# DLRM tower: one-hot lookups accumulate in the idle gram PSUM banks, transposes keep their own banks and counters, PE warm-up matmuls, re-interleaved step order

A Trainium2 kernel in raw Bass, reviewed for correctness before it was run.

## The reference

~~~python
import numpy as np
import jax
import jax.numpy as jnp
def _softmax(x, axis=-1):
    return jax.nn.softmax(x, axis=axis)
def _gelu(x):
    return jax.nn.gelu(x, approximate=True)
def _silu(x):
    return jax.nn.silu(x)
def _sigmoid(x):
    return jax.nn.sigmoid(x)
def _layernorm(x, axis=-1, eps=1e-05):
    m = jnp.mean(x, axis=axis, keepdims=True)
    v = jnp.var(x, axis=axis, keepdims=True)
    return (x - m) / jnp.sqrt(v + eps)
def _scatter_add(tgt, idx, src, axis=0):
    return tgt.at[idx].add(src)
def _segment_sum(src, seg, n):
    return jax.ops.segment_sum(src, seg, n)
kernel_name = 'mk_dlrm_tower_d1_rec_r8_eea472'
def setup_inputs(seed: int=0):
    np.random.seed(seed)
    _w = jnp.asarray
    def _rec_inputs():
        import jax
        import jax.numpy as jnp
        _tk = jax.random.key(seed)
        ids = jnp.stack([jax.random.randint(jax.random.fold_in(_tk, 200 + f), (512,), 0, v, jnp.int32) for f, v in enumerate([125000, 1000, 1000, 1000, 1250, 1000, 12500, 1000, 12500, 1250, 1250, 1250, 12500, 12500, 12500, 12500, 1000, 1250, 1000, 1000, 1000, 12500, 1000, 12500, 1250, 1250])], axis=1)
        tbl_0 = 0.05 * jax.random.normal(jax.random.fold_in(_tk, 500 + 0), (125000, 128), jnp.float32)
        tbl_1 = 0.05 * jax.random.normal(jax.random.fold_in(_tk, 500 + 1), (1000, 128), jnp.float32)
        tbl_2 = 0.05 * jax.random.normal(jax.random.fold_in(_tk, 500 + 2), (1000, 128), jnp.float32)
        tbl_3 = 0.05 * jax.random.normal(jax.random.fold_in(_tk, 500 + 3), (1000, 128), jnp.float32)
        tbl_4 = 0.05 * jax.random.normal(jax.random.fold_in(_tk, 500 + 4), (1250, 128), jnp.float32)
        tbl_5 = 0.05 * jax.random.normal(jax.random.fold_in(_tk, 500 + 5), (1000, 128), jnp.float32)
        tbl_6 = 0.05 * jax.random.normal(jax.random.fold_in(_tk, 500 + 6), (12500, 128), jnp.float32)
        tbl_7 = 0.05 * jax.random.normal(jax.random.fold_in(_tk, 500 + 7), (1000, 128), jnp.float32)
        tbl_8 = 0.05 * jax.random.normal(jax.random.fold_in(_tk, 500 + 8), (12500, 128), jnp.float32)
        tbl_9 = 0.05 * jax.random.normal(jax.random.fold_in(_tk, 500 + 9), (1250, 128), jnp.float32)
        tbl_10 = 0.05 * jax.random.normal(jax.random.fold_in(_tk, 500 + 10), (1250, 128), jnp.float32)
        tbl_11 = 0.05 * jax.random.normal(jax.random.fold_in(_tk, 500 + 11), (1250, 128), jnp.float32)
        tbl_12 = 0.05 * jax.random.normal(jax.random.fold_in(_tk, 500 + 12), (12500, 128), jnp.float32)
        tbl_13 = 0.05 * jax.random.normal(jax.random.fold_in(_tk, 500 + 13), (12500, 128), jnp.float32)
        tbl_14 = 0.05 * jax.random.normal(jax.random.fold_in(_tk, 500 + 14), (12500, 128), jnp.float32)
        tbl_15 = 0.05 * jax.random.normal(jax.random.fold_in(_tk, 500 + 15), (12500, 128), jnp.float32)
        tbl_16 = 0.05 * jax.random.normal(jax.random.fold_in(_tk, 500 + 16), (1000, 128), jnp.float32)
        tbl_17 = 0.05 * jax.random.normal(jax.random.fold_in(_tk, 500 + 17), (1250, 128), jnp.float32)
        tbl_18 = 0.05 * jax.random.normal(jax.random.fold_in(_tk, 500 + 18), (1000, 128), jnp.float32)
        tbl_19 = 0.05 * jax.random.normal(jax.random.fold_in(_tk, 500 + 19), (1000, 128), jnp.float32)
        tbl_20 = 0.05 * jax.random.normal(jax.random.fold_in(_tk, 500 + 20), (1000, 128), jnp.float32)
        tbl_21 = 0.05 * jax.random.normal(jax.random.fold_in(_tk, 500 + 21), (12500, 128), jnp.float32)
        tbl_22 = 0.05 * jax.random.normal(jax.random.fold_in(_tk, 500 + 22), (1000, 128), jnp.float32)
        tbl_23 = 0.05 * jax.random.normal(jax.random.fold_in(_tk, 500 + 23), (12500, 128), jnp.float32)
        tbl_24 = 0.05 * jax.random.normal(jax.random.fold_in(_tk, 500 + 24), (1250, 128), jnp.float32)
        tbl_25 = 0.05 * jax.random.normal(jax.random.fold_in(_tk, 500 + 25), (1250, 128), jnp.float32)
        _rk = jax.random.fold_in(_tk, 7)
        r_bottom_output = -0.000520686 + 1.00062 * jax.random.normal(jax.random.fold_in(_rk, 101), (512, 128), jnp.float32)
        W_top1 = 0.0456912 * jax.random.normal(jax.random.fold_in(_tk, 801), (479, 512), jnp.float32)
        W_top2 = 0.0441942 * jax.random.normal(jax.random.fold_in(_tk, 802), (512, 256), jnp.float32)
        W_top3 = 0.0625 * jax.random.normal(jax.random.fold_in(_tk, 803), (256, 1), jnp.float32)
        b_top1 = jnp.zeros((512,), jnp.float32)
        b_top2 = jnp.zeros((256,), jnp.float32)
        return (r_bottom_output, ids, tbl_0, tbl_1, tbl_2, tbl_3, tbl_4, tbl_5, tbl_6, tbl_7, tbl_8, tbl_9, tbl_10, tbl_11, tbl_12, tbl_13, tbl_14, tbl_15, tbl_16, tbl_17, tbl_18, tbl_19, tbl_20, tbl_21, tbl_22, tbl_23, tbl_24, tbl_25, W_top1, b_top1, W_top2, b_top2, W_top3)
    r_bottom_output, ids, tbl_0, tbl_1, tbl_2, tbl_3, tbl_4, tbl_5, tbl_6, tbl_7, tbl_8, tbl_9, tbl_10, tbl_11, tbl_12, tbl_13, tbl_14, tbl_15, tbl_16, tbl_17, tbl_18, tbl_19, tbl_20, tbl_21, tbl_22, tbl_23, tbl_24, tbl_25, W_top1, b_top1, W_top2, b_top2, W_top3 = _rec_inputs()
    def _L0_rec_setup():
        import jax, jax.numpy as jnp
        import numpy as np
        NUM_FEATURES = 27
        _TRIU_I, _TRIU_J = np.triu_indices(NUM_FEATURES, k=1)
        key = jax.random.key(seed)
        k1, k2 = jax.random.split(key)
        bottom_output = jax.random.normal(k1, (2048, 128), dtype=jnp.float32)
        embeddings = jax.random.normal(k2, (2048, 26, 128), dtype=jnp.float32)
        return {'bottom_output': bottom_output, 'embeddings': embeddings}
    _L0_rec_all = _L0_rec_setup()
    _L0_rec_in = {k: v for k, v in _L0_rec_all.items() if k in ()}
    del _L0_rec_all
    return {'r_bottom_output': r_bottom_output, 'ids': ids, 'tbl_0': tbl_0, 'tbl_1': tbl_1, 'tbl_2': tbl_2, 'tbl_3': tbl_3, 'tbl_4': tbl_4, 'tbl_5': tbl_5, 'tbl_6': tbl_6, 'tbl_7': tbl_7, 'tbl_8': tbl_8, 'tbl_9': tbl_9, 'tbl_10': tbl_10, 'tbl_11': tbl_11, 'tbl_12': tbl_12, 'tbl_13': tbl_13, 'tbl_14': tbl_14, 'tbl_15': tbl_15, 'tbl_16': tbl_16, 'tbl_17': tbl_17, 'tbl_18': tbl_18, 'tbl_19': tbl_19, 'tbl_20': tbl_20, 'tbl_21': tbl_21, 'tbl_22': tbl_22, 'tbl_23': tbl_23, 'tbl_24': tbl_24, 'tbl_25': tbl_25, 'W_top1': W_top1, 'b_top1': b_top1, 'W_top2': W_top2, 'b_top2': b_top2, 'W_top3': W_top3}
def reference(r_bottom_output, ids, tbl_0, tbl_1, tbl_2, tbl_3, tbl_4, tbl_5, tbl_6, tbl_7, tbl_8, tbl_9, tbl_10, tbl_11, tbl_12, tbl_13, tbl_14, tbl_15, tbl_16, tbl_17, tbl_18, tbl_19, tbl_20, tbl_21, tbl_22, tbl_23, tbl_24, tbl_25, W_top1, b_top1, W_top2, b_top2, W_top3):
    import jax
    import jax.numpy as jnp
    def _L0_rec_ref(bottom_output, embeddings):
        import jax, jax.numpy as jnp
        import numpy as np
        NUM_FEATURES = 27
        _TRIU_I, _TRIU_J = np.triu_indices(NUM_FEATURES, k=1)
        all_emb = jnp.concatenate([bottom_output[:, None, :], embeddings], axis=1)
        gram = jnp.einsum('bfd,bgd->bfg', all_emb, all_emb)
        return gram[:, _TRIU_I, _TRIU_J]
    e = jnp.stack([tbl_0[ids[:, 0]], tbl_1[ids[:, 1]], tbl_2[ids[:, 2]], tbl_3[ids[:, 3]], tbl_4[ids[:, 4]], tbl_5[ids[:, 5]], tbl_6[ids[:, 6]], tbl_7[ids[:, 7]], tbl_8[ids[:, 8]], tbl_9[ids[:, 9]], tbl_10[ids[:, 10]], tbl_11[ids[:, 11]], tbl_12[ids[:, 12]], tbl_13[ids[:, 13]], tbl_14[ids[:, 14]], tbl_15[ids[:, 15]], tbl_16[ids[:, 16]], tbl_17[ids[:, 17]], tbl_18[ids[:, 18]], tbl_19[ids[:, 19]], tbl_20[ids[:, 20]], tbl_21[ids[:, 21]], tbl_22[ids[:, 22]], tbl_23[ids[:, 23]], tbl_24[ids[:, 24]], tbl_25[ids[:, 25]]], axis=1)
    z = _L0_rec_ref(r_bottom_output, e)
    z = z.reshape(z.shape[0], -1)
    h = jnp.concatenate([z, r_bottom_output], axis=1)
    h = jnp.maximum(h @ W_top1 + b_top1, 0.0)
    h = jnp.maximum(h @ W_top2 + b_top2, 0.0)
    y = h @ W_top3
    return y
_drawn_inputs = setup_inputs
def setup_inputs(seed=0):
    import zlib
    import numpy as np
    out = dict(_drawn_inputs(seed))
    spreads = {'b_top1': (0.0, 0.1), 'b_top2': (0.0, 0.1)}
    factors = {}
    for name, (base, spread) in spreads.items():
        noise = np.random.default_rng([zlib.crc32(name.encode()), seed]).standard_normal(out[name].shape)
        drawn = base * np.exp(spread * noise) if base else spread * noise
        out[name] = jnp.asarray(drawn.astype(out[name].dtype))
    for name, factor in factors.items():
        out[name] = (out[name] * factor).astype(out[name].dtype)
    return out
~~~

## The kernel before

This version passed the check below.

~~~python
import concourse.bass as bass
from concourse import mybir
from contextlib import ExitStack
P = 128
B = 512
T = B // P
D = 128
NF = 27
FP = 32
NJ = 4
Q = P // NJ
HALF = NF // 2 + 1
NBLK = 4
TOP = NF - 1 - HALF
H1, H2 = 512, 256
C1, C2 = H1 // P, H2 // P
ONEHOT = [1, 2, 3, 5, 7, 16]
GATHER = [f for f in range(26) if f not in ONEHOT]
NO = len(ONEHOT)
NG = len(GATHER)
SLOTS = [0] + [f + 1 for f in GATHER] + [f + 1 for f in ONEHOT]
OR = 8
OP = 125
TB = 4
_CUTS = [*range(0, NG - 1, TB), NG, NG + 1] if NG % TB == 0 else [*range(0, NG, TB), NG, NG + 1]
BATCHES = list(zip(_CUTS[:-1], _CUTS[1:]))
NBT = len(BATCHES)
NBANK = 2
NTBL = 4
GH = 8
NH = Q // GH
def steps():
    hot = [("hot", i) for i in range(NO)]
    turn = [[("turn", t, n) for n in range(NBT)] for t in range(T)]
    out = hot[:2]
    for n, x in enumerate(hot[2:]):
        out += turn[0][n:n + 1] + [x]
    out += turn[0][NO - 2:]
    for t in range(T - 1):
        gram = [("gram", t, h) for h in range(NH)]
        l1, l2, l3 = ([(layer, t)] for layer in ("l1", "l2", "l3"))
        nxt = turn[t + 1]
        if t == 0:
            out += gram[:1] + nxt[:1] + gram[1:3] + nxt[1:2] + gram[3:] + nxt[2:3] + l1 + nxt[3:4] + l2 + nxt[4:] + l3
        else:
            out += gram[:3] + nxt[:1] + gram[3:] + nxt[1:2] + l1 + nxt[2:3] + l2 + nxt[3:4] + l3 + nxt[4:]
    t = T - 1
    return out + [("gram", t, h) for h in range(NH)] + [("l1", t), ("l2", t), ("l3", t)]
STEPS = steps()
FEATURES = [x for x in STEPS if x[0] in ("hot", "turn")]
TAKERS = ["act" if x[0] == "hot" or x[1] == 0 or x[2] % 2 == 0 else "dve" for x in FEATURES]
def column(s, row):
    c = s if s < row < s + HALF else s + HALF
    return c if row < NF and c < NF and c != row and s < HALF else None
def pair_place():
    places = []
    for a in range(FP // 8):
        for b in range(NBLK):
            for row in range(FP):
                c = column(NBLK * b + a, row)
                if c is not None:
                    i, j = sorted((SLOTS[row], SLOTS[c]))
                    places.append((FP * a + row, b, i * NF - i * (i + 1) // 2 + j - i - 1))
    return places
def tower(nc, bottom, ids, ids_t, tbls, w1p, w1b, b1, w2, b2, w3, out):
    fp32, bf16, fp16, i32 = (mybir.dt.float32, mybir.dt.bfloat16, mybir.dt.float16, mybir.dt.int32)
    ALU = mybir.AluOpType
    ACT = mybir.ActivationFunctionType
    ctx = ExitStack()
    with ctx:
        def sb(name, shape, dt=fp32):
            return ctx.enter_context(nc.sbuf_tensor(name, shape, dt))
        def ps(name, shape):
            return ctx.enter_context(nc.psum_tensor(name, shape, fp32))
        def sem(name):
            return ctx.enter_context(nc.semaphore(name))
        ident = sb("ident", [P, P])
        ids_sb = sb("ids_sb", [P, T, 26], i32)
        emb = sb("emb", [P, T, NG + 1, D])
        embT = sb("embT", [P, T, Q, NJ, FP])
        z_sb = sb("z_sb", [P, 2, 2, NBLK, NJ, Q])
        place_i = sb("place_i", [P, NBLK, NJ, GH], i32)
        place_f = sb("place_f", [P, NBLK, NJ, GH])
        other = sb("other", [P, NBLK, NJ, GH], i32)
        w1p_sb = sb("w1p_sb", [P, NBLK, H1])
        w1b_sb = sb("w1b_sb", [P, H1])
        w2_sb = sb("w2_sb", [P, C1, H2])
        w3_sb = sb("w3_sb", [P, C2])
        b1_sb = sb("b1_sb", [P, C1])
        b2_sb = sb("b2_sb", [P, C2])
        h1_sb = sb("h1_sb", [P, C1, P])
        h2_sb = sb("h2_sb", [P, C2, P])
        y_sb = sb("y_sb", [1, B])
        row_i = sb("row_i", [P, OR], i32)
        row_f = sb("row_f", [P, OR])
        tbl_sb = sb("tbl_sb", [P, NTBL, OR, D])
        rest_sb = sb("rest_sb", [P, 2, OR, D])
        low_sb = sb("low_sb", [P, 2, OR, D], bf16)
        ids_bc = sb("ids_bc", [P, NTBL, B], i32)
        ids_h = sb("ids_h", [P, 2, B], fp16)
        hot = sb("hot", [P, 2, OR, B], bf16)
        feat_ps = [ps(f"feat_ps{i}", [P, TB * P]) for i in range(NBANK)]
        gram_ps = [ps(f"gram_ps{i}", [P, GH, P]) for i in range(2)]
        low_ps = ps("low_ps", [P, 4, P])
        high_ps = ps("high_ps", [P, 4, P])
        h1_ps = [low_ps[:, 0, :], low_ps[:, 1, :], high_ps[:, 0, :], high_ps[:, 1, :]]
        h2_ps = [low_ps[:, 2, :], high_ps[:, 2, :]]
        y_ps = high_ps[0:1, 3, :]
        ids_in = sem("ids_in")
        bottom_in = sem("bottom_in")
        w1_in, w2_in, w3_in, bias_in = sem("w1_in"), sem("w2_in"), sem("w3_in"), sem("bias_in")
        tbl_in = [sem(f"tbl_in{i}") for i in range(NTBL)]
        idbc_in = [sem(f"idbc_in{i}") for i in range(NTBL)]
        gathered = [[sem(f"gathered{t}_{n}") for n in range(NBT)] for t in range(T)]
        const_set = sem("const_set")
        ident_zero = sem("ident_zero")
        place_set = sem("place_set")
        row_ready = sem("row_ready")
        pad_zero = sem("pad_zero")
        idh_ready = sem("idh_ready")
        rest_ready = sem("rest_ready")
        low_ready = sem("low_ready")
        hot_ready = sem("hot_ready")
        z_zero = sem("z_zero")
        place_ready = sem("place_ready")
        other_ready = sem("other_ready")
        z_ready = sem("z_ready")
        feat_done = sem("feat_done")
        feat_out = {"act": sem("feat_out_act"), "dve": sem("feat_out_dve")}
        gram_done = sem("gram_done")
        gram_out = {"act": sem("gram_out_act"), "dve": sem("gram_out_dve")}
        l1_done, l2_done, l3_done = sem("l1_done"), sem("l2_done"), sem("l3_done")
        h1_act, h1_dve, h2_act, h2_dve = sem("h1_act"), sem("h1_dve"), sem("h2_act"), sem("h2_dve")
        y_out = sem("y_out")
        stored = sem("stored")
        block = ctx.enter_context(nc.Block())
        def wait_hot(eng, i):
            eng.wait_ge(feat_done, FEATURES.index(("hot", i)) + 1)
        def wait_taken(eng, u):
            e = TAKERS[u]
            eng.wait_ge(feat_out[e], sum(TAKERS[v] == e for v in range(u + 1)))
        def wait_features(eng, t):
            last = max(FEATURES.index(("turn", t, NBT - 1)), FEATURES.index(("hot", NO - 1)))
            for e in ("act", "dve"):
                eng.wait_ge(feat_out[e], sum(TAKERS[v] == e for v in range(last + 1)))
        def take_feature(eng, copy, x):
            u = FEATURES.index(x)
            eng.wait_ge(feat_done, u + 1)
            bank = feat_ps[u % NBANK]
            if x[0] == "hot":
                src = bank[:].rearrange("p (j q t) -> p t j q", t=T, j=NJ)
                dst = embT[:, :, :, :, NG + 1 + x[1]].rearrange("p t q j -> p t j q")
            else:
                s0, s1 = BATCHES[x[2]]
                src = bank[:, 0:(s1 - s0) * P].rearrange("p (s j q) -> p j q s", s=s1 - s0, j=NJ)
                dst = embT[:, x[1], :, :, s0:s1].rearrange("p q j s -> p j q s")
            copy(dst, src).then_inc(feat_out[TAKERS[u]], 1)
        def take_gram(eng, copy, t, h, quadrants, who):
            n = t * NH + h
            eng.wait_ge(gram_done, n + 1)
            if n == 0:
                eng.wait_ge(z_zero, 1)
            if h == 0 and t >= 2:
                eng.wait_ge(l1_done, 2 * (t - 1))
            for j in quadrants:
                own = gram_ps[n % 2][FP * j:FP * (j + 1), :, FP * j:FP * (j + 1)]\
                    .rearrange("p q (w b a) -> p w b q a", w=2, a=4)
                for a in range(4):
                    nb = sum(NBLK * b + a < HALF for b in range(NBLK))
                    last = copy(z_sb[FP * a:FP * (a + 1), t % 2, :, 0:nb, j, h * GH:(h + 1) * GH],
                                own[:, :, 0:nb, :, a])
            last.then_inc(gram_out[who], 1)
        def merge(dve, t, h):
            n = t * NH + h
            for e in ("act", "dve"):
                dve.wait_ge(gram_out[e], n + 1)
            if n == 0:
                dve.wait_ge(other_ready, 1)
            part = z_sb[:, t % 2, :, :, :, h * GH:(h + 1) * GH]
            nc.vector.copy_predicated(part[:, 0], other[:], part[:, 1]).then_inc(z_ready, 1)
        def relu(eng, who, out, src, bias):
            if who == "act":
                return nc.scalar.activation(out, src, ACT.Relu, bias=bias)
            return nc.vector.tensor_scalar(out, src, bias, 0.0, ALU.add, ALU.max)
        def layer1_out(eng, who, t):
            first, done = (0, h1_act) if who == "act" else (2, h1_dve)
            if t == 0:
                eng.wait_ge(bias_in, 32)
            eng.wait_ge(l1_done, 2 * t + 1 + (who == "dve"))
            for c in (first, first + 1):
                last = relu(eng, who, h1_sb[:, c, :], h1_ps[c], b1_sb[:, c:c + 1])
            last.then_inc(done, 1)
        def layer2_out(eng, who, t):
            m, done = (0, h2_act) if who == "act" else (1, h2_dve)
            eng.wait_ge(l2_done, 2 * t + 1 + m)
            relu(eng, who, h2_sb[:, m, :], h2_ps[m], b2_sb[:, m:m + 1]).then_inc(done, 1)
        @block.sync
        def _(sp):
            def load_table(i):
                if i >= NTBL:
                    wait_hot(sp, i - NTBL)
                sp.dma_start(ids_bc[:, i % NTBL, :], ids_t[ONEHOT[i]:ONEHOT[i] + 1, :].to_broadcast([P, B]))\
                  .then_inc(idbc_in[i % NTBL], 16)
                sp.dma_start(tbl_sb[0:OP, i % NTBL, :, :],
                             tbls[ONEHOT[i]].rearrange("(p r) d -> p r d", r=OR)).then_inc(tbl_in[i % NTBL], 16)
            sp.dma_start(ids_sb[:], ids.rearrange("(p t) f -> p t f", p=P)).then_inc(ids_in, 16)
            load_table(0)
            load_table(1)
            sp.dma_start(emb[:, :, 0, :], bottom.rearrange("(p t) d -> p t d", p=P)).then_inc(bottom_in, 16)
            load_table(2)
            load_table(3)
            sp.dma_start(w1p_sb[:], w1p).then_inc(w1_in, 16)
            sp.dma_start(w1b_sb[:], w1b).then_inc(w1_in, 16)
            sp.dma_start(w2_sb[:], w2.rearrange("(k p) n -> p k n", p=P)).then_inc(w2_in, 16)
            with nc.allow_non_contiguous_dma(reason="a few hundred bias and W_top3 values"):
                sp.dma_start(b1_sb[:], b1.rearrange("(c p) -> p c", p=P)).then_inc(bias_in, 16)
                sp.dma_start(b2_sb[:], b2.rearrange("(c p) -> p c", p=P)).then_inc(bias_in, 16)
                sp.dma_start(w3_sb[:], w3.rearrange("(c p) o -> p (c o)", p=P)).then_inc(w3_in, 16)
            for i in range(NTBL, NO):
                load_table(i)
            sp.wait_ge(y_out, T)
            sp.dma_start(out.rearrange("b o -> o b"), y_sb[:]).then_inc(stored, 16)
            sp.wait_ge(stored, 16)
        @block.gpsimd
        def _(pool):
            pool.memset(ident[:], 0.0).then_inc(ident_zero, 1)
            pool.iota(row_i[:], pattern=[[1, OR]], base=0, channel_multiplier=OR).then_inc(const_set, 1)
            pool.iota(place_i[:], pattern=[[-NBLK, NBLK], [0, NJ], [0, GH]], base=0,
                      channel_multiplier=1).then_inc(place_set, 1)
            pool.wait_ge(ident_zero, 1)
            pool.affine_select(out=ident[:], in_=ident[:], compare_op=ALU.not_equal, fill=1.0, base=0,
                               pattern=[[-1, P]], channel_multiplier=1).then_inc(const_set, 1)
            pool.wait_ge(ids_in, 16)
            for t in range(T):
                for n, (s0, s1) in enumerate(BATCHES):
                    for s in range(max(s0, 1), s1):
                        f = GATHER[s - 1]
                        pool.indirect_dma_start(emb[:, t, s, :], None, tbls[f],
                                                bass.IndirectOffsetOnAxis(ids_sb[:, t, f:f + 1], 0))\
                            .then_inc(gathered[t][n], 16)
        @block.scalar
        def _(act):
            def cast_ids(i):
                act.wait_ge(idbc_in[i % NTBL], 16 * (i // NTBL + 1))
                if i >= 2:
                    act.wait_ge(hot_ready, OR * (i - 1))
                nc.scalar.copy(ids_h[0:OP, i % 2, :], ids_bc[0:OP, i % NTBL, :]).then_inc(idh_ready, 1)
            cast_ids(0)
            for x in STEPS:
                if x[0] == "hot" and x[1] + 1 < NO:
                    cast_ids(x[1] + 1)
                if x in FEATURES and TAKERS[FEATURES.index(x)] == "act":
                    take_feature(act, nc.scalar.copy, x)
                elif x[0] == "gram":
                    take_gram(act, nc.scalar.copy, x[1], x[2], (2, 3), "act")
                elif x[0] == "l1":
                    layer1_out(act, "act", x[1])
                elif x[0] == "l2":
                    layer2_out(act, "act", x[1])
                elif x[0] == "l3":
                    t = x[1]
                    act.wait_ge(l3_done, t + 1)
                    nc.scalar.copy(y_sb[:].rearrange("o (p t) -> o p t", t=T)[:, :, t], y_ps).then_inc(y_out, 1)
        @block.vector
        def _(dve):
            nc.vector.memset(z_sb[:].rearrange("p u w b j q -> p (u w b j q)"), 0.0).then_inc(z_zero, 1)
            dve.wait_ge(const_set, 2)
            nc.vector.tensor_copy(row_f[:], row_i[:]).then_inc(row_ready, 1)
            dve.wait_ge(row_ready, 1)
            for i in range(NO):
                b, a = i % 2, i % NTBL
                upper = tbl_sb[0:OP, a].bitcast(bf16).rearrange("p r (d w) -> p r d w", w=2)[:, :, :, 1]
                middle = rest_sb[0:OP, b].bitcast(bf16).rearrange("p r (d w) -> p r d w", w=2)[:, :, :, 1]
                dve.wait_ge(idh_ready, i + 1)
                if i >= 2:
                    wait_hot(dve, i - 2)
                for r in range(OR):
                    nc.vector.tensor_scalar(hot[0:OP, b, r, :], ids_h[0:OP, b, :], row_f[0:OP, r:r + 1],
                                            None, ALU.is_equal).then_inc(hot_ready, 1)
                dve.wait_ge(tbl_in[a], 16 * (i // NTBL + 1))
                nc.vector.tensor_tensor(rest_sb[0:OP, b], tbl_sb[0:OP, a], upper, ALU.subtract)\
                    .then_inc(rest_ready, 1)
                dve.wait_ge(rest_ready, i + 1)
                nc.vector.tensor_tensor(low_sb[0:OP, b], rest_sb[0:OP, b], middle, ALU.subtract)\
                    .then_inc(low_ready, 1)
                if i == 1:
                    nc.vector.memset(embT[:, :, :, :, NF:FP].rearrange("p t q j s -> p (t q j) s"), 0.0)\
                        .then_inc(pad_zero, 1)
                if i == 2:
                    dve.wait_ge(place_set, 1)
                    for a in range(4):
                        nc.vector.tensor_scalar(place_f[FP * a:FP * (a + 1)], place_i[FP * a:FP * (a + 1)],
                                                float(-FP * a - a - HALF // 2), None, ALU.add)\
                            .then_inc(place_ready, 1)
                    dve.wait_ge(place_ready, 4)
                    nc.vector.tensor_tensor(place_f[:], place_f[:], place_f[:], ALU.mult).then_inc(place_ready, 1)
                    dve.wait_ge(place_ready, 5)
                    nc.vector.tensor_scalar(other[:], place_f[:], float((HALF // 2 - 1) ** 2) + 0.5, None,
                                            ALU.is_gt).then_inc(other_ready, 1)
            for x in STEPS:
                if x in FEATURES and TAKERS[FEATURES.index(x)] == "dve":
                    take_feature(dve, nc.vector.tensor_copy, x)
                elif x[0] == "gram":
                    t = x[1]
                    take_gram(dve, nc.vector.tensor_copy, t, x[2], (0, 1), "dve")
                    merge(dve, t, x[2])
                elif x[0] == "l1":
                    layer1_out(dve, "dve", x[1])
                elif x[0] == "l2":
                    layer2_out(dve, "dve", x[1])
        @block.tensor
        def _(pe):
            def hot_table(i):
                b, a, u = i % 2, i % NTBL, FEATURES.index(("hot", i))
                upper = tbl_sb[0:OP, a].bitcast(bf16).rearrange("p r (d w) -> p r d w", w=2)[:, :, :, 1]
                middle = rest_sb[0:OP, b].bitcast(bf16).rearrange("p r (d w) -> p r d w", w=2)[:, :, :, 1]
                pe.wait_ge(tbl_in[a], 16 * (i // NTBL + 1))
                if u >= NBANK:
                    wait_taken(pe, u - NBANK)
                for r in range(OR):
                    pe.wait_ge(hot_ready, OR * i + r + 1)
                    nc.tensor.matmul(feat_ps[u % NBANK][:], upper[:, r, :], hot[0:OP, b, r, :],
                                     start=(r == 0), stop=False)
                pe.wait_ge(rest_ready, i + 1)
                for r in range(OR):
                    nc.tensor.matmul(feat_ps[u % NBANK][:], middle[:, r, :], hot[0:OP, b, r, :],
                                     start=False, stop=False)
                pe.wait_ge(low_ready, i + 1)
                for r in range(OR):
                    last = nc.tensor.matmul(feat_ps[u % NBANK][:], low_sb[0:OP, b, r, :], hot[0:OP, b, r, :],
                                            start=False, stop=(r == OR - 1))
                last.then_inc(feat_done, 1)
            def transposes(t, n):
                s0, s1 = BATCHES[n]
                u = FEATURES.index(("turn", t, n))
                if n == 0 and t == 0:
                    pe.wait_ge(bottom_in, 16)
                    pe.wait_ge(const_set, 2)
                pe.wait_ge(gathered[t][n], 16 * (s1 - max(s0, 1)))
                wait_taken(pe, u - NBANK)
                for s in range(s0, s1):
                    last = nc.tensor.transpose(feat_ps[u % NBANK][:, (s - s0) * P:(s - s0 + 1) * P],
                                               emb[:, t, s, :], ident[:])
                last.then_inc(feat_done, 1)
            def gram(t, h):
                if h == 0:
                    wait_features(pe, t)
                    if t == 0:
                        pe.wait_ge(pad_zero, 1)
                n = t * NH + h
                if n >= 2:
                    for who in ("act", "dve"):
                        pe.wait_ge(gram_out[who], n - 1)
                for g in range(GH):
                    q = h * GH + g
                    own = embT[:, t, q, :, :]
                    moving = bass.AP(own.tensor, own.offset, [own.ap[0], [FP, NJ], [HALF, 2], [1, 16]])
                    last = nc.tensor.matmul(
                        gram_ps[n % 2][:, g, :].rearrange("p (j w s) -> p j w s", j=NJ, w=2),
                        own.rearrange("p j s -> p (j s)"), moving, start=True, stop=True)
                last.then_inc(gram_done, 1)
            def layer1(t):
                if t == 0:
                    pe.wait_ge(w1_in, 32)
                else:
                    pe.wait_ge(y_out, t)
                for c in range(C1):
                    nc.tensor.matmul(h1_ps[c].rearrange("p (j q) -> p j q", j=NJ),
                                     w1b_sb[:, c * P:(c + 1) * P],
                                     embT[:, t, :, :, 0].rearrange("p q j -> p j q"),
                                     start=(c % 2 == 0), stop=False, skip_group_check=True)
                pe.wait_ge(z_ready, NH * (t + 1))
                for c in range(C1):
                    for b in range(NBLK):
                        rows = P if NBLK * b + 3 < HALF else FP * (HALF - NBLK * b)
                        last = nc.tensor.matmul(h1_ps[c], w1p_sb[0:rows, b, c * P:(c + 1) * P],
                                                z_sb[0:rows, t % 2, 0, b, :, :].rearrange("p j q -> p (j q)"),
                                                start=False, stop=(b == NBLK - 1), skip_group_check=True)
                    if c % 2:
                        last.then_inc(l1_done, 1)
            def layer2(t):
                if t == 0:
                    pe.wait_ge(w2_in, 16)
                pe.wait_ge(h1_act, t + 1)
                for m in range(C2):
                    for c in range(C1):
                        if m == 0 and c == 2:
                            pe.wait_ge(h1_dve, t + 1)
                        last = nc.tensor.matmul(h2_ps[m], w2_sb[:, c, m * P:(m + 1) * P], h1_sb[:, c, :],
                                                start=(c == 0), stop=(c == C1 - 1))
                    last.then_inc(l2_done, 1)
            def layer3(t):
                if t == 0:
                    pe.wait_ge(w3_in, 16)
                pe.wait_ge(h2_act, t + 1)
                pe.wait_ge(h2_dve, t + 1)
                for m in range(C2):
                    last = nc.tensor.matmul(y_ps, w3_sb[:, m:m + 1], h2_sb[:, m, :],
                                            start=(m == 0), stop=(m == C2 - 1))
                last.then_inc(l3_done, 1)
            for x in STEPS:
                if x[0] == "hot":
                    hot_table(x[1])
                elif x[0] == "turn":
                    transposes(x[1], x[2])
                elif x[0] == "gram":
                    gram(x[1], x[2])
                elif x[0] == "l1":
                    layer1(x[1])
                elif x[0] == "l2":
                    layer2(x[1])
                else:
                    layer3(x[1])
_TABLES = [f"tbl_{f}" for f in range(26)]
def kernel(**inputs):
    import numpy as _np
    import concourse.bacc as _bacc
    from concourse import mybir as _mybir
    from concourse.bass_utils import run_bass_kernel_spmd as _run
    nc = _bacc.Bacc("TRN2", target_bir_lowering=False, num_devices=1)
    pairs = NF * (NF - 1) // 2
    w1 = _np.asarray(inputs["W_top1"])
    ids = _np.asarray(inputs["ids"])
    w1_pairs = _np.zeros((P, NBLK, H1), w1.dtype)
    for part, block, row in pair_place():
        w1_pairs[part, block] = w1[row]
    laid = {
        "r_bottom_output": inputs["r_bottom_output"],
        "ids": ids,
        "ids_t": ids.T,
        **{name: inputs[name] for name in _TABLES},
        "w1_pairs": w1_pairs,
        "w1_bottom": w1[pairs:],
        "b_top1": inputs["b_top1"], "W_top2": inputs["W_top2"], "b_top2": inputs["b_top2"],
        "W_top3": inputs["W_top3"],
    }
    arrays, aps = {}, {}
    for name, a in laid.items():
        a = _np.ascontiguousarray(a)
        arrays[f"in_{name}_dram"] = a
        aps[name] = nc.dram_tensor(f"in_{name}_dram", a.shape, _mybir.dt.from_np(a.dtype),
                                   kind="ExternalInput").ap()
    out = nc.dram_tensor("out_0_dram", (B, 1), _mybir.dt.float32, kind="ExternalOutput").ap()
    tower(nc, aps["r_bottom_output"], aps["ids"], aps["ids_t"], [aps[n] for n in _TABLES],
          aps["w1_pairs"], aps["w1_bottom"], aps["b_top1"], aps["W_top2"], aps["b_top2"],
          aps["W_top3"], out)
    r = _run(nc, [arrays], core_ids=[0])
    return r.results[0]["out_0_dram"]
~~~

## The change

The one-hot table lookups and the feature transposes used to alternate over one pair of PSUM banks under one shared pair of counters, so each could hold up the other. The lookups now accumulate in the first bank of each `gram_ps` tensor, which is idle until the first gram. They get their own `hot_done` and `hot_out` semaphores, while the transposes keep `turn_ps` with `turn_done` and `turn_out`. Ten matmuls on a zeroed bf16 tile keep TensorE busy before the first data arrives, and the steps of the first row tiles are interleaved more finely with the next tile's transposes.

~~~diff
--- before.py
+++ after.py
@@ -26,8 +26,9 @@
 BATCHES = list(zip(_CUTS[:-1], _CUTS[1:]))
 NBT = len(BATCHES)
 NBANK = 2
 NTBL = 4
+WARM = 10
 GH = 8
 NH = Q // GH
 def steps():
     hot = [("hot", i) for i in range(NO)]
@@ -40,16 +41,18 @@
         gram = [("gram", t, h) for h in range(NH)]
         l1, l2, l3 = ([(layer, t)] for layer in ("l1", "l2", "l3"))
         nxt = turn[t + 1]
         if t == 0:
-            out += gram[:1] + nxt[:1] + gram[1:3] + nxt[1:2] + gram[3:] + nxt[2:3] + l1 + nxt[3:4] + l2 + nxt[4:] + l3
+            for x, y in zip(gram + l1 + l2, nxt):
+                out += [x, y]
         else:
-            out += gram[:3] + nxt[:1] + gram[3:] + nxt[1:2] + l1 + nxt[2:3] + l2 + nxt[3:4] + l3 + nxt[4:]
+            out += gram[:2] + nxt[:1] + gram[2:] + nxt[1:2] + l1 + nxt[2:3] + l2 + nxt[3:4]
+        out += l3 + nxt[4 if t else len(gram) + 2:]
     t = T - 1
     return out + [("gram", t, h) for h in range(NH)] + [("l1", t), ("l2", t), ("l3", t)]
 STEPS = steps()
-FEATURES = [x for x in STEPS if x[0] in ("hot", "turn")]
-TAKERS = ["act" if x[0] == "hot" or x[1] == 0 or x[2] % 2 == 0 else "dve" for x in FEATURES]
+TURNS = [x for x in STEPS if x[0] == "turn"]
+TAKERS = ["act" if x[1] == 0 or x[2] % 2 == 0 else "dve" for x in TURNS]
 def column(s, row):
     c = s if s < row < s + HALF else s + HALF
     return c if row < NF and c < NF and c != row and s < HALF else None
 def pair_place():
@@ -90,17 +93,18 @@
         b2_sb = sb("b2_sb", [P, C2])
         h1_sb = sb("h1_sb", [P, C1, P])
         h2_sb = sb("h2_sb", [P, C2, P])
         y_sb = sb("y_sb", [1, B])
+        warm_sb = sb("warm_sb", [P, B], bf16)
         row_i = sb("row_i", [P, OR], i32)
         row_f = sb("row_f", [P, OR])
         tbl_sb = sb("tbl_sb", [P, NTBL, OR, D])
         rest_sb = sb("rest_sb", [P, 2, OR, D])
         low_sb = sb("low_sb", [P, 2, OR, D], bf16)
         ids_bc = sb("ids_bc", [P, NTBL, B], i32)
         ids_h = sb("ids_h", [P, 2, B], fp16)
         hot = sb("hot", [P, 2, OR, B], bf16)
-        feat_ps = [ps(f"feat_ps{i}", [P, TB * P]) for i in range(NBANK)]
+        turn_ps = [ps(f"turn_ps{i}", [P, TB * P]) for i in range(NBANK)]
         gram_ps = [ps(f"gram_ps{i}", [P, GH, P]) for i in range(2)]
         low_ps = ps("low_ps", [P, 4, P])
         high_ps = ps("high_ps", [P, 4, P])
         h1_ps = [low_ps[:, 0, :], low_ps[:, 1, :], high_ps[:, 0, :], high_ps[:, 1, :]]
@@ -120,42 +124,44 @@
         idh_ready = sem("idh_ready")
         rest_ready = sem("rest_ready")
         low_ready = sem("low_ready")
         hot_ready = sem("hot_ready")
+        warm_ready = sem("warm_ready")
         z_zero = sem("z_zero")
         place_ready = sem("place_ready")
         other_ready = sem("other_ready")
         z_ready = sem("z_ready")
-        feat_done = sem("feat_done")
-        feat_out = {"act": sem("feat_out_act"), "dve": sem("feat_out_dve")}
+        turn_done = sem("turn_done")
+        hot_done = sem("hot_done")
+        hot_out = sem("hot_out")
+        turn_out = {"act": sem("turn_out_act"), "dve": sem("turn_out_dve")}
         gram_done = sem("gram_done")
         gram_out = {"act": sem("gram_out_act"), "dve": sem("gram_out_dve")}
         l1_done, l2_done, l3_done = sem("l1_done"), sem("l2_done"), sem("l3_done")
         h1_act, h1_dve, h2_act, h2_dve = sem("h1_act"), sem("h1_dve"), sem("h2_act"), sem("h2_dve")
         y_out = sem("y_out")
         stored = sem("stored")
         block = ctx.enter_context(nc.Block())
-        def wait_hot(eng, i):
-            eng.wait_ge(feat_done, FEATURES.index(("hot", i)) + 1)
-        def wait_taken(eng, u):
+        def wait_turned(eng, u):
             e = TAKERS[u]
-            eng.wait_ge(feat_out[e], sum(TAKERS[v] == e for v in range(u + 1)))
+            eng.wait_ge(turn_out[e], sum(TAKERS[v] == e for v in range(u + 1)))
         def wait_features(eng, t):
-            last = max(FEATURES.index(("turn", t, NBT - 1)), FEATURES.index(("hot", NO - 1)))
+            last = TURNS.index(("turn", t, NBT - 1))
             for e in ("act", "dve"):
-                eng.wait_ge(feat_out[e], sum(TAKERS[v] == e for v in range(last + 1)))
-        def take_feature(eng, copy, x):
-            u = FEATURES.index(x)
-            eng.wait_ge(feat_done, u + 1)
-            bank = feat_ps[u % NBANK]
-            if x[0] == "hot":
-                src = bank[:].rearrange("p (j q t) -> p t j q", t=T, j=NJ)
-                dst = embT[:, :, :, :, NG + 1 + x[1]].rearrange("p t q j -> p t j q")
-            else:
-                s0, s1 = BATCHES[x[2]]
-                src = bank[:, 0:(s1 - s0) * P].rearrange("p (s j q) -> p j q s", s=s1 - s0, j=NJ)
-                dst = embT[:, x[1], :, :, s0:s1].rearrange("p q j s -> p j q s")
-            copy(dst, src).then_inc(feat_out[TAKERS[u]], 1)
+                n = sum(TAKERS[v] == e for v in range(last + 1))
+                if n:
+                    eng.wait_ge(turn_out[e], n)
+            if t == 0:
+                eng.wait_ge(hot_out, NO)
+        def take_turn(eng, copy, x):
+            u = TURNS.index(x)
+            s0, s1 = BATCHES[x[2]]
+            eng.wait_ge(turn_done, u + 1)
+            src = turn_ps[u % NBANK][:, 0:(s1 - s0) * P].rearrange("p (s j q) -> p j q s", s=s1 - s0, j=NJ)
+            dst = embT[:, x[1], :, :, s0:s1].rearrange("p q j s -> p j q s")
+            copy(dst, src).then_inc(turn_out[TAKERS[u]], 1)
+        def hot_bank(i):
+            return gram_ps[i % 2][:, 0:TB, :].rearrange("p g c -> p (g c)")
         def take_gram(eng, copy, t, h, quadrants, who):
             n = t * NH + h
             eng.wait_ge(gram_done, n + 1)
             if n == 0:
@@ -197,9 +203,9 @@
         @block.sync
         def _(sp):
             def load_table(i):
                 if i >= NTBL:
-                    wait_hot(sp, i - NTBL)
+                    sp.wait_ge(hot_done, i - NTBL + 1)
                 sp.dma_start(ids_bc[:, i % NTBL, :], ids_t[ONEHOT[i]:ONEHOT[i] + 1, :].to_broadcast([P, B]))\
                   .then_inc(idbc_in[i % NTBL], 16)
                 sp.dma_start(tbl_sb[0:OP, i % NTBL, :, :],
                              tbls[ONEHOT[i]].rearrange("(p r) d -> p r d", r=OR)).then_inc(tbl_in[i % NTBL], 16)
@@ -248,10 +254,15 @@
             cast_ids(0)
             for x in STEPS:
                 if x[0] == "hot" and x[1] + 1 < NO:
                     cast_ids(x[1] + 1)
-                if x in FEATURES and TAKERS[FEATURES.index(x)] == "act":
-                    take_feature(act, nc.scalar.copy, x)
+                if x[0] == "hot":
+                    i = x[1]
+                    act.wait_ge(hot_done, i + 1)
+                    nc.scalar.copy(embT[:, :, :, :, NG + 1 + i].rearrange("p t q j -> p t j q"),
+                                   hot_bank(i).rearrange("p (j q t) -> p t j q", t=T, j=NJ)).then_inc(hot_out, 1)
+                elif x[0] == "turn" and TAKERS[TURNS.index(x)] == "act":
+                    take_turn(act, nc.scalar.copy, x)
                 elif x[0] == "gram":
                     take_gram(act, nc.scalar.copy, x[1], x[2], (2, 3), "act")
                 elif x[0] == "l1":
                     layer1_out(act, "act", x[1])
@@ -262,8 +273,9 @@
                     act.wait_ge(l3_done, t + 1)
                     nc.scalar.copy(y_sb[:].rearrange("o (p t) -> o p t", t=T)[:, :, t], y_ps).then_inc(y_out, 1)
         @block.vector
         def _(dve):
+            nc.vector.memset(warm_sb[:], 0.0).then_inc(warm_ready, 1)
             nc.vector.memset(z_sb[:].rearrange("p u w b j q -> p (u w b j q)"), 0.0).then_inc(z_zero, 1)
             dve.wait_ge(const_set, 2)
             nc.vector.tensor_copy(row_f[:], row_i[:]).then_inc(row_ready, 1)
             dve.wait_ge(row_ready, 1)
@@ -272,9 +284,9 @@
                 upper = tbl_sb[0:OP, a].bitcast(bf16).rearrange("p r (d w) -> p r d w", w=2)[:, :, :, 1]
                 middle = rest_sb[0:OP, b].bitcast(bf16).rearrange("p r (d w) -> p r d w", w=2)[:, :, :, 1]
                 dve.wait_ge(idh_ready, i + 1)
                 if i >= 2:
-                    wait_hot(dve, i - 2)
+                    dve.wait_ge(hot_done, i - 1)
                 for r in range(OR):
                     nc.vector.tensor_scalar(hot[0:OP, b, r, :], ids_h[0:OP, b, :], row_f[0:OP, r:r + 1],
                                             None, ALU.is_equal).then_inc(hot_ready, 1)
                 dve.wait_ge(tbl_in[a], 16 * (i // NTBL + 1))
@@ -297,10 +309,10 @@
                     dve.wait_ge(place_ready, 5)
                     nc.vector.tensor_scalar(other[:], place_f[:], float((HALF // 2 - 1) ** 2) + 0.5, None,
                                             ALU.is_gt).then_inc(other_ready, 1)
             for x in STEPS:
-                if x in FEATURES and TAKERS[FEATURES.index(x)] == "dve":
-                    take_feature(dve, nc.vector.tensor_copy, x)
+                if x[0] == "turn" and TAKERS[TURNS.index(x)] == "dve":
+                    take_turn(dve, nc.vector.tensor_copy, x)
                 elif x[0] == "gram":
                     t = x[1]
                     take_gram(dve, nc.vector.tensor_copy, t, x[2], (0, 1), "dve")
                     merge(dve, t, x[2])
@@ -309,40 +321,44 @@
                 elif x[0] == "l2":
                     layer2_out(dve, "dve", x[1])
         @block.tensor
         def _(pe):
+            pe.wait_ge(warm_ready, 1)
+            for _ in range(WARM):
+                nc.tensor.matmul(turn_ps[0][:], warm_sb[:, 0:P], warm_sb[:], start=True, stop=True)
             def hot_table(i):
-                b, a, u = i % 2, i % NTBL, FEATURES.index(("hot", i))
+                b, a, bank = i % 2, i % NTBL, hot_bank(i)
                 upper = tbl_sb[0:OP, a].bitcast(bf16).rearrange("p r (d w) -> p r d w", w=2)[:, :, :, 1]
                 middle = rest_sb[0:OP, b].bitcast(bf16).rearrange("p r (d w) -> p r d w", w=2)[:, :, :, 1]
                 pe.wait_ge(tbl_in[a], 16 * (i // NTBL + 1))
-                if u >= NBANK:
-                    wait_taken(pe, u - NBANK)
+                if i >= 2:
+                    pe.wait_ge(hot_out, i - 1)
                 for r in range(OR):
                     pe.wait_ge(hot_ready, OR * i + r + 1)
-                    nc.tensor.matmul(feat_ps[u % NBANK][:], upper[:, r, :], hot[0:OP, b, r, :],
+                    nc.tensor.matmul(bank, upper[:, r, :], hot[0:OP, b, r, :],
                                      start=(r == 0), stop=False)
                 pe.wait_ge(rest_ready, i + 1)
                 for r in range(OR):
-                    nc.tensor.matmul(feat_ps[u % NBANK][:], middle[:, r, :], hot[0:OP, b, r, :],
+                    nc.tensor.matmul(bank, middle[:, r, :], hot[0:OP, b, r, :],
                                      start=False, stop=False)
                 pe.wait_ge(low_ready, i + 1)
                 for r in range(OR):
-                    last = nc.tensor.matmul(feat_ps[u % NBANK][:], low_sb[0:OP, b, r, :], hot[0:OP, b, r, :],
+                    last = nc.tensor.matmul(bank, low_sb[0:OP, b, r, :], hot[0:OP, b, r, :],
                                             start=False, stop=(r == OR - 1))
-                last.then_inc(feat_done, 1)
+                last.then_inc(hot_done, 1)
             def transposes(t, n):
                 s0, s1 = BATCHES[n]
-                u = FEATURES.index(("turn", t, n))
+                u = TURNS.index(("turn", t, n))
                 if n == 0 and t == 0:
                     pe.wait_ge(bottom_in, 16)
                     pe.wait_ge(const_set, 2)
                 pe.wait_ge(gathered[t][n], 16 * (s1 - max(s0, 1)))
-                wait_taken(pe, u - NBANK)
+                if u >= NBANK:
+                    wait_turned(pe, u - NBANK)
                 for s in range(s0, s1):
-                    last = nc.tensor.transpose(feat_ps[u % NBANK][:, (s - s0) * P:(s - s0 + 1) * P],
+                    last = nc.tensor.transpose(turn_ps[u % NBANK][:, (s - s0) * P:(s - s0 + 1) * P],
                                                emb[:, t, s, :], ident[:])
-                last.then_inc(feat_done, 1)
+                last.then_inc(turn_done, 1)
             def gram(t, h):
                 if h == 0:
                     wait_features(pe, t)
                     if t == 0:
~~~

## The check

The check is the build for the chip, then a run in the instruction-level simulator with its race detector on. The run must end, and the outputs must be finite and agree with the reference within bounds. The ways it can end:

A. it passes
B. a data race: two accesses to the same memory (SBUF, PSUM or DRAM) that nothing orders, a PSUM bank conflict among them
C. a semaphore race: a wait that different increments can meet, or an increment or clear that is not ordered with a wait and can change what the wait sees
D. deadlock or hang: instructions wait on each other for ever, whether the build finds the cycle, the simulator stops, or the run times out
E. NaN or inf turns up in an output or on the way
F. wrong values: finite, but they differ from the reference by more than the check allows
G. a read of memory that was never written or still holds another tile's data, or an access out of bounds
H. the build refuses the kernel: no space, an operand or instruction that the hardware rules do not allow, or a check of the builder such as low-precision accumulation
I. the chip stops the program with an error

## The review, before the run

**Gram banks with two uses (least trust).** `hot_bank(i)` is `gram_ps[i % 2][:, 0:TB, :]`, columns 0..511 of a two-bank tensor, so each 512-wide fp32 output fills exactly one bank.
- Lookup i ≥ 2 waits `hot_out >= i - 1`, so the copy of lookup i-2 has finished. Lookups 0 and 1 find their banks unused.
- Grams n=0 and n=1 have no `gram_out` wait. Gram (0,0) calls `wait_features(pe, 0)`, which waits `hot_out >= NO` = 6, so all six lookup copies are done. Gram n=1 follows it in PE order.
- Every lookup precedes the first gram in `STEPS`, so the sharing never goes back.
- The 24 matmuls of a lookup run consecutively, with start only at r=0 of the first group, so no other start clears the bank midway.

**Transpose banks.** `TURNS` runs t-major, so u = 6t + n. For u ≥ 2, `wait_turned(pe, u - NBANK)` waits for the actual taker of u-2, counted on that engine's own semaphore. u=0 and u=1 need no wait, because nothing has read those banks.

**Warm-up.** Ten matmuls write `turn_ps[0]`, each closed by start and stop. The next writer of that bank is transpose (0,0) on the same engine. The Trainium skill's PSUM page says matmuls complete in program order, and the kernel already relies on that with one increment on the last of four transposes. `warm_sb` is fully memset by DVE, and PE waits `warm_ready >= 1`.

**Counts in `wait_features`.** For t=0 it needs act 6, dve 0 (skipped by `if n`) and hot 6. For t=1 it needs act 9 and dve 3; t=2 needs 12 and 6; t=3 needs 15 and 9. Each matches the increments made up to that point. Each new semaphore has one incrementing engine and only rises.

**Ordering that the old shared counter gave.**
- SP reloads `tbl_sb` and `ids_bc` slot i-4 after `hot_done >= i - 3`. PE reaches that count only after `rest_ready` and `hot_ready` for that table, so the DVE and ACT reads are covered.
- DVE rewrites `hot`, `rest_sb` and `low_sb` after `hot_done >= i - 1`, which means lookup i-2 is complete.
- `embT` slots are disjoint: transposes 0..20, lookups 21..26, pad 27..31. The pad still has `pad_zero`.

**Step order.** For t=0, `zip(gram + l1 + l2, nxt)` pairs 6 with 6, then l3, and `nxt[6:]` is empty. For t=1 and t=2, slices 0, 1, 2, 3 and 4: cover all six transposes. No step is lost or repeated. l3(t-1) still precedes l1(t), as `y_out >= t` needs.

**Deadlock.** PE, ACT and DVE walk the same list. Of the consumer work in that list, PE step k waits only on that from earlier steps, and a consumer waits on PE step k. `cast_ids(i+1)` is issued before ACT waits on lookup i. DVE's preliminary loop waits only on lookups whose inputs it has already made. SP's loads of tables 4 and 5 wait on lookups 0 and 1.

**Gram and layer buffers.** `z_sb` reuse still waits `l1_done >= 2 * (t - 1)`. ACT and DVE read different quadrants of a gram bank. The `low_ps` and `high_ps` waits are untouched.

**Space.** PSUM use is 2 + 4 + 2 = 8 banks, as before. SBUF is about 195,072 bytes per partition including 1,024 for `warm_sb`, under roughly 208 KiB usable. Semaphores number about 69 of the 256 on the core, of which some are reserved.

**Shapes and names.** Merging `p g c -> p (g c)` is contiguous (steps 128 and 1). The source and destination orders of the lookup copy are unchanged. No use of `FEATURES`, `feat_ps`, `wait_hot` or `wait_taken` remains.

**Numerics.** The same three-part split accumulates in the same order; only the bank moved. The warm-up output is overwritten before any read, since each batch reads only the columns its own transposes wrote.

Chances: A 93%, B 2.5%, C 0.5%, D 1%, E 0.3%, F 1%, G 0.7%, H 0.8%, I 0.2%.

Forecast: A

## The result

The version passed the check.

## Why

The version passed. The explanation below comes from reading the code; no run with a part left out is shown.

**Two uses of the gram banks.** `hot_bank(i)` takes the first 512 fp32 columns of `gram_ps[i % 2]`, which is one bank. Lookups 0 and 1 meet untouched banks. From lookup 2 on, PE executes `pe.wait_ge(hot_out, i - 1)`, and that count means the copies of lookups 0 to i-2 are finished, the last of which emptied this bank.

The handover to the grams is the line `eng.wait_ge(hot_out, NO)`, reached through `wait_features(pe, 0)` before gram n=0. Six copies are then complete, and gram n=1 follows in PE order. `STEPS` places all six lookups before any gram, so the banks never return to the first use. A lookup moved behind gram (0,0) would have PE waiting for a sixth `hot_out` that needs that later lookup: a deadlock.

**Transpose banks.** `wait_turned(pe, u - NBANK)` waits on the engine that really copied the earlier batch out. For u=9, batch (1,3), the earlier user of `turn_ps[1]` is u=7, batch (1,1), taken by DVE. Waiting on ACT's semaphore there would be a race. PE's preceding gram n=3 only requires two `gram_out` increments from DVE, and DVE makes both before it copies batch (1,1).

**Table slots.** The split moved SP's wait to `sp.wait_ge(hot_done, i - NTBL + 1)`. Table 4 goes into slot 0 after lookup 0 is done. That lookup itself waited for `hot_ready` and `rest_ready`, so ACT's read of `ids_bc` and DVE's reads of `tbl_sb` are behind it too. Without the `+ 1`, table 4 would wait for zero, and its DMA could overwrite the slot under lookup 0.

**Step list.** For t=0 the `zip` pairs six steps with six batches, and `nxt[4 if t else len(gram) + 2:]` is `nxt[6:]`, which is empty. A plain `nxt[4:]` would repeat batches (1,4) and (1,5). `TURNS.index` returns the first occurrence, so the second copy's `turn_done` wait would already be met and the copy would be unordered with the second transposes.

**Counts.** `TAKERS` gives ACT 6, 9, 12, 15 and DVE 0, 3, 6, 9 at the ends of the four row tiles, which are the numbers that `wait_features` computes. Each new semaphore is incremented by one engine and is never cleared.

**Warm-up.** `warm_sb` is written whole before `warm_ready`, so no unwritten byte is read. Its product lands in `turn_ps[0]`, whose next writer is transpose (0,0) on PE; the bank is first read after that transpose's `turn_done`.

**Numbers.** The three matmul groups of a lookup keep their order and their single start, so only the bank changed.

**Not settled.** Some of the new waits overlap with orders that exist otherwise. ACT's `cast_ids(i)` comes after ACT's own wait for lookup i-2, so DVE's `dve.wait_ge(hot_done, i - 1)` is implied through `idh_ready`. The two `hot_out` waits repeat an order that ACT's program order also gives. Whether the detector would accept the latter without them is not run. No timing is shown, so whether the change made the kernel faster is open.

## On a chip

The pass says nothing of the gain from the ten warm-up matmuls: by the Trainium skill's TensorE page, ten cold 512-column matmuls last about 4.3 µs against a free-running 3.4 µs activity window, so the clock may well rise, but it falls again if PE then idles too long for the first table. Nothing shown measures that wait, or any run on a chip.

## The review in hindsight

The forecast was right. The deciding step was following both uses of the gram banks to a counted wait: `hot_out >= i - 1` between lookups, then "which waits `hot_out >= NO` = 6" before gram n=0, with the remark that every lookup precedes the first gram in `STEPS`. Together with the transposes' wait on the actual taker, that closed the new sharing.

The review also worked the `wait_features` counts out for all four row tiles and covered the SP reload through `rest_ready` and `hot_ready`, the place where replacing one shared counter could most easily have lost an order.

Its bank and SBUF totals hold: 2 + 4 + 2 banks, and the listed tensors do sum to 195,072 bytes per partition. The deadlock argument was short but sound. It did not note that some of the new waits are implied by others, which changes nothing in the outcome.

## What to carry to other kernels

When one shared counter is split in two, list every wait that used the old one and ask which reads and writes by other engines it covered, then show that the new count still covers them. When an idle PSUM bank gets a second use, find the wait that ends the first use and check in the step order that the first use never comes back. When a schedule is built from slices, expand it to the full list: a repeated step whose number comes from `index` finds its wait already met.
